# A change to a kernel

A Trainium2 kernel in raw Bass. Each change is traced through the code before it is run; then its result is given, and at the end why.

## The inputs

The reference program's inputs, by name, type and shape:

~~~text
x: float32 [2048, 512]
src: int32 [32768]
dst: int32 [32768]
edge_attr_16: float32 [32768, 16]
edge_attr_64: float32 [32768, 64]
L0_gnn_Wq: float32 [512, 512]
L0_gnn_bq: float32 [512]
L0_gnn_Wk: float32 [512, 512]
L0_gnn_bk: float32 [512]
L0_gnn_Wv: float32 [512, 512]
L0_gnn_bv: float32 [512]
L0_gnn_Wo: float32 [512, 512]
L0_gnn_bo: float32 [512]
L0_gnn_We: float32 [16, 8]
L0_gnn_be: float32 [8]
L0_mix_Wq: float32 [512, 512]
L0_mix_Wk: float32 [512, 512]
L0_mix_Wv: float32 [512, 512]
L0_mix_Wo: float32 [512, 512]
L0_mix_bo: float32 [512]
L0_mix_proj: float32 [266, 64]
L0_ffn_Wq: float32 [512, 512]
L0_ffn_Wgate: float32 [512, 4]
L0_ffn_Wk: float32 [512, 512]
L0_ffn_Wv: float32 [512, 512]
L0_ffn_Wb: float32 [512, 8]
L0_ffn_Wa: float32 [512, 8]
L0_ffn_A_log: float32 [8]
L0_ffn_dt_bias: float32 [8]
L0_ffn_Wg: float32 [512, 512]
L0_ffn_o_norm_weight: float32 [64]
L0_ffn_Wo: float32 [512, 512]
L1_gnn_W_e: float32 [64, 512]
L1_gnn_b_e: float32 [512]
L1_gnn_W1: float32 [512, 1024]
L1_gnn_b1: float32 [1024]
L1_gnn_g1: float32 [1024]
L1_gnn_beta1: float32 [1024]
L1_gnn_W2: float32 [1024, 512]
L1_gnn_b2: float32 [512]
L1_gnn_g2: float32 [512]
L1_gnn_beta2: float32 [512]
L1_gnn_eps: float32 []
L1_mix_W_qkv: float32 [1536, 512]
L1_mix_W_proj: float32 [512, 512]
L1_mix_b_proj: float32 [512]
L1_ffn_gate_weight: float32 [1, 512, 8]
L1_ffn_experts: float32 [8, 512, 512]
~~~

## The kernel

This version passes the check below. Parts that the changes do not touch are left out, as marked.

~~~python
import numpy as np
import concourse.bass as bass
from concourse import mybir
from contextlib import ExitStack
F32 = mybir.dt.float32
I32 = mybir.dt.int32
F32H = mybir.dt.float32r
BF16 = mybir.dt.bfloat16
ALU = mybir.AluOpType
AF = mybir.ActivationFunctionType
AX = mybir.AxisListType
P = 128
# ... lines 13 to 19 left out
EC = E // P
# ... lines 21 to 23 left out
TG = 2
EG = EC // TG + NT
ET = EG * TG
EB = EC + NT * HALVES * TG
# ... lines 28 to 40 left out
ST = SL // P
FE, CAP = 8, N // 8
EPS_LN = 1e-5
RESET = -8192.0
def constants():
    r = np.arange(P)[:, None]
    c = np.arange(P)[None, :]
    parts = {
# ... lines 49 to 52 left out
        "after": (r > c),
# ... lines 54 to 66 left out
    at, n = {}, 0
    for name, a in parts.items():
        at[name] = (n, a.shape[1])
# ... lines 70 to 74 left out
    def up(self, by=1):
        self.total += by
        return self.sem, by
    def at(self, n):
        return self.sem, self.base + n
    def now(self):
        return self.sem, self.base + self.total
class Signals:
    def __init__(self, nc, ctx):
        self.nc, self.ctx, self.idle, self.n = nc, ctx, {"": [], "hw": [], "sw": []}, 0
    def take(self, kind=""):
        if not self.idle[kind]:
            self.n += 1
            self.idle[kind].append(Signal(self.ctx.enter_context(self.nc.semaphore(f"signal_{kind}{self.n}"))))
        return self.idle[kind].pop(0)
    def several(self, n, kind=""):
        return [self.take(kind) for _ in range(n)]
    def give_back(self, kind, signals):
        for s in signals:
            s.base, s.total = s.base + s.total, 0
            self.idle[kind].append(s)
def in_turn(count, width, phases, gap=0, tail=None):
    live, beside, n, wait = [], [], 0, 0
    while n < count or live or beside:
        wait -= 1
        while n < count and len(live) < width and wait <= 0:
            live.append([n, 0])
# ... lines 102 to 117 left out
def program(nc, I, const_at, out):
# ... lines 119 to 121 left out
    with ctx:
# ... lines 123 to 146 left out
        def tensors(s, stage):
            def sb(name, shape, dt=F32):
                return s.enter_context(nc.sbuf_tensor(f"{stage}_{name}", shape, dt))
# ... lines 150 to 233 left out
        for i, n in enumerate(("src", "dst")):
# ... lines 235 to 248 left out
        def add_offset(first, last):
            part = rec0[:, first:last, 0:H]
            POOL.tensor_tensor(part, part, rep(be[:, :], last - first), ALU.add).then_inc(*offset.up())
# ... lines 252 to 377 left out
        def scalar():
            def edge_bias(j):
                ACT.wait_ge(*biased.at(j + 1))
                ACT.activation(rec0[:, 8 * j:8 * j + 8, 0:H], bank[3 + j % 2][:, 0:64].rearrange("p (a b) -> p a b", b=H),
                               AF.Copy).then_inc(*added.up())
            def norm_move(t):
                ACT.wait_ge(*ln_turned.at(t + 1))
                ACT.activation(xnT[:, :, t * P:(t + 1) * P], bank[6 + t % 2].rearrange("p (c n) -> p c n", c=KC),
                               AF.Copy).then_inc(*ln_moved.up())
            def gather_sums(b):
                ACT.wait_ge(*summed.at(b + 1))
                ACT.activation(sq[:, 4 * b % SQ, :], bank[5], AF.Copy).then_inc(*gathered.up())
            def set_diagonal(b):
                side, m = b // 4, b % 4
                ACT.wait_ge(*sums_turned.at(b + 1))
                ACT.activation(diag[:, side, :, 2 * m:2 * m + 2].rearrange("p (n k) i -> p n k i", n=4),
                               bank[6].rearrange("p (k n c) -> p n k c", k=4, n=4)[:, :, :, 0:2], AF.Copy,
                               scale=-0.5 * dn * dn).then_inc(*diagonal.up())
            for i in range(NF):
# ... lines 397 to 401 left out
                ACT.activation((tK, tQ)[side][:, 4 * nb:4 * nb + 4, m, :], bank[i % 2].rearrange("p (t n) -> p t n", n=P), AF.Copy)
# ... lines 403 to 414 left out
                ACT.activation(eaT[:, i % 2, :], bank[2][:, 0:P], AF.Copy).then_inc(*copied.up())
# ... lines 416 to 423 left out
        def ranks_of(n, part, to):
            b0, ranks = part * NK, bank[7]
# ... lines 426 to 443 left out
            if part > 0:
# ... lines 445 to 529 left out
        (scored, least, v_done, v_free, column, column_min, spread, stab, shifted, scored2, exped, plus, used, held, cx_turned,
# ... lines 531 to 538 left out
        def scatter_edges(rec1, first, last, sc_edge, attr_in, extra_in, ahead, loads=True, place_=place[:, 1, :], extra_=extra, skip=0):
            attr = I["edge_attr_64"].rearrange("(p c) w -> p c w", p=P)
            def load(i):
                at = i % CB * CH
                if i - first >= CB:
                    POOL.wait_ge(*sc_edge[i % CB].at(16 * CH * len(range(first + (i - first) % CB, i, CB))))
# ... lines 545 to 548 left out
            load(first)
            for i in range(first, last):
                if i + 1 < last:
                    load(i + 1)
                POOL.wait_ge(*attr_in[i % CB].at(16 * len(range(first + (i - first) % CB, i + 1, CB))))
                POOL.wait_ge(*extra_in.at(i - first + 1))
                for c in range(i * CH, (i + 1) * CH):
                    ahead(c - first * CH)
# ... lines 557 to 559 left out
        def pool():
# ... lines 561 to 575 left out
            steps = (EC - at) // 2
# ... lines 577 to 579 left out
            def ahead(n):
                if n % 2 == 0:
                    POOL.wait_ge(*q_scored.at(steps + n // 2 + 1))
# ... lines 583 to 587 left out
        def scores(of, t, p, n):
            for i in range(2):
                half = slice(HD * i, HD * (i + 1))
# ... lines 591 to 601 left out
        def tensor():
# ... lines 603 to 646 left out
            def turn_context(p):
                PE.wait_ge(*held.at(p + 1))
# ... lines 649 to 729 left out
        def scalar():
            ACT.wait_ge(*ones_set.at(1))
            for t in range(NT):
# ... lines 733 to 735 left out
                ACT.activation(va[:, t, :, 0:HD], bank[4 + t % 2].rearrange("p (h d) -> p h d", h=H),
                               AF.Copy).then_inc(*v_free.up())
# ... lines 738 to 760 left out
            for n in range(NP + 4):
# ... lines 762 to 764 left out
                if n >= 4 and n % 4 == 1:
                    ACT.wait_ge(*o_turned.at(t + 1))
                    ACT.activation(oT[:, t % 2, :], bank[7], AF.Copy).then_inc(*oT_ready.up())
        def vector():
# ... lines 769 to 783 left out
            def hold(p):
# ... lines 785 to 787 left out
                DVE.tensor_copy(ctx_t[:, :], bank[4 + p % 2][0:HV, :]).then_inc(*held.up())
# ... lines 789 to 871 left out
        PER, SOME = 16, 4
# ... lines 873 to 882 left out
        with ExitStack() as s:
# ... lines 884 to 894 left out
            blocks, groups = EB // SOME, EB // TG
            def by_vector(u):
                return u % 5 == 4
            def sync():
                for g in range(EB // PER):
# ... lines 900 to 902 left out
                    if g == 2:
                        for w_, n in zip((wq, wk, wv, wo), "qkvo"):
                            SP.dma_start(w_[:, :, :], rows(I[f"L0_gnn_W{n}"])).then_inc(*w_in.up(16))
            def tiles_of(b):
                i = b * SOME
                return i // PER, slice(i % PER, i % PER + SOME)
            def scalar():
# ... lines 910 to 916 left out
                for b in range(blocks):
# ... lines 918 to 927 left out
                near(blocks - 1)
# ... lines 929 to 959 left out
            def vector():
# ... lines 961 to 971 left out
                for u in range(groups):
                    if u % 4 == 0:
                        _, starts = nc.values_load_multi_w_load_instructions(
# ... lines 975 to 984 left out
                    if u % 2 == 0 and u // 2 + 3 < blocks:
# ... lines 986 to 992 left out
        with ExitStack() as s:
# ... lines 994 to 1013 left out
            halves = (slice(0, G), slice(G, 2 * G))
# ... lines 1015 to 1022 left out
            def sync():
# ... lines 1024 to 1028 left out
                for _, what, n in sorted(work):
                    if what == "weights":
                        SP.wait_ge(*unit_done.at(8 * NT // 2))
                        for i, w in enumerate("qk"):
# ... lines 1033 to 1043 left out
            def scalar():
# ... lines 1045 to 1061 left out
                for t in range(STEPS):
# ... lines 1063 to 1071 left out
                    if 1 <= t <= NT:
                        ACT.wait_ge(*turned.at(t))
                        for j in range(2):
                            a = ACT.activation(pT[:, 4 * j:4 * j + 4, :].rearrange("p h n -> p (h n)"), A[:, j, :], AF.Copy)
# ... lines 1076 to 1079 left out
                    if 1 <= t <= NT:
                        ACT.wait_ge(*mixed.at(t))
                        ACT.activation(oT[:, :, :].rearrange("p c n -> p (c n)"), main_bank(t - 1), AF.Copy
                                       ).then_inc(*oT_ready.up())
                    if 2 <= t < NT + 2:
                        u = t - 2
                        ACT.wait_ge(*turned1.at(u + 1))
                        ACT.activation(xnT[:, :, u * P:(u + 1) * P], main_bank(u).rearrange("p (c n) -> p c n", c=KC),
                                       AF.Copy).then_inc(*moved1.up())
# ... lines 1089 to 1109 left out
            def tensor():
# ... lines 1111 to 1132 left out
                for t in range(STEPS):
                    g, cols = t // 2, slice(t % 2 * P, (t % 2 + 1) * P)
                    A, B = pairs[(t - 1) % 2], main_bank(t - 1)
                    more = units_from(t)
                    if t < NT:
# ... lines 1138 to 1140 left out
                        for p in range(KC):
                            for i in range(2):
                                half = slice(HD * i, HD * (i + 1))
# ... lines 1144 to 1186 left out
            def vector():
# ... lines 1188 to 1208 left out
                for t in range(STEPS):
# ... lines 1210 to 1214 left out
                    if t < NT:
                        DVE.wait_ge(*scored.at(t + 1))
                        by_parity = sc[:, q, :, :].rearrange("p (k i) (a j) -> p i k a j", i=2, a=HALVES)
                        for i in range(2):
                            got = pairs[q][:, i, :].rearrange("p (k g a j) -> p g k a j", k=KC, g=2, a=HALVES)
                            added_ = bias[:, t, :, :, :].rearrange("p a (k i) j -> p i k a j", i=2)
                            for g, part in enumerate(halves):
                                a = DVE.tensor_tensor(by_parity[part, i], got[part, g], added_[part, i], ALU.add)
# ... lines 1223 to 1229 left out
                    if t < NT:
# ... lines 1231 to 1239 left out
                        for part in halves:
                            a = DVE.tensor_tensor(own[part, q, :, part], sc[part, q, :, :], mid(mx[part, q, 2, :], G), ALU.mult)
# ... lines 1242 to 1273 left out
        with ExitStack() as s:
# ... lines 1275 to 1281 left out
            big = {n: sb(n, [P, EX, NT]) for n in ("lg", "pr", "sel", "w", "prev", "pos", "base", "tot", "first", "tmp",
# ... lines 1283 to 1295 left out
            product, active, squared, summed, variance, inverse, halved, scaled, placed = signals = sig.several(9)
# ... lines 1297 to 1309 left out
            def tensor():
                for n in range(3 * NT):
# ... lines 1312 to 1321 left out
                    a.then_inc(*product.up())
                PE.wait_ge(*wg_in.at(16))
                for t in range(EARLY_GATES):
# ... lines 1325 to 1329 left out
                    a.then_inc(*product.up())
            def scalar():
# ... lines 1332 to 1342 left out
                for t in range(NT):
# ... lines 1344 to 1346 left out
                    for k in range(3):
                        n = 3 * t + k
                        ACT.wait_ge(*product.at(n + 1))
# ... lines 1350 to 1354 left out
                for t in range(EARLY_GATES):
                    n = 3 * NT + t
                    ACT.wait_ge(*product.at(n + 1))
# ... lines 1358 to 1398 left out
            def vector():
# ... lines 1400 to 1432 left out
                for j in range(2):
                    step(DVE.tensor_tensor(V["first"], V["sel"], V["prev"], ALU.mult))
                    if j == 0:
                        step(DVE.tensor_tensor(V["first"], V["sel"], V["first"], ALU.subtract))
                    for k, n in enumerate(("pos", "w", "reset")):
                        step(DVE.tensor_tensor(V["tmp"], V["first"], V[n], ALU.mult))
# ... lines 1439 to 1476 left out
        with ExitStack() as s:
# ... lines 1478 to 1481 left out
            R = 10
            BT = 4
            NBT = ST // BT
            NC = 2 * ST
            MID, MAIN = 17.8, 19.2
            ALONE, TWO, FIRST = 18, 16, 18
            gt = rates_of
            eg = sb("eg", [P, 3, ST, H])
            ep = sb("ep", [P, ST, PR])
            bg = sb("bg", [P, ST, H])
            state = sb("state", [P, 2, PR, HD])
            qk = keep[:, 0:6 * D].rearrange("p (a b d) -> p a b d", a=3, b=2)
            kv = sb("kv", [P, 2, 2, D])
            dec = sb("dec", [P, 2, HG, P])
            rate_half = keep[:, 6 * D:7 * D].rearrange("p (a t h) -> p a t h", a=2, t=ST)
            dec_half = sb("dec_half", [P, 2, HG, P], F32H)
            after_half = sb("after_half", [P, P], F32H)
            mask_bits = sb("mask_bits", [P, 2, P], BF16)
            xg = keep[:, 6 * D:8 * D].rearrange("p (a d) -> p a d", d=D)
            BA = sb("BA", [P, R, H, 2, P])
            more_kq = sb("more_kq", [P, R - 8, 2 * PR * P])
            some_kq = X[:, :, :].rearrange("p (r a) d -> p r (a d)", a=2)
            U = sb("U", [P, 2, H, P])
            Lf = sb("Lf", [P, 2, H, 64])
            Zs = sb("Zs", [P, 2, HG, 32])
            Zb = sb("Zb", [P, 2, HG, 64])
            Bs, Us, Ls = (sb(n, [P, 32, 32]) for n in ("Bs", "Us", "Ls"))
            tmp = sb("tmp", [P, 32, 32])
            kd, r_, w = (sb(n, [P, HG, HD]) for n in ("kd", "r", "w"))
            o = sb("o", [P, 3, HG, HD])
            sol_b, sol_u, sol_l = (scratch(n, (NBT, P, 32 * 32)) for n in ("sol_b", "sol_u", "sol_l"))
            bs_in, b_out, u_out, l_out = dma_once = sig.several(4, "hw")
            qk_in, kv_in = sig.several(3, "hw"), sig.several(2, "hw")
            ul_in = sig.several(2, "hw")
            o_out = sig.several(3, "hw")
            wg_in = sig.take("hw")
            xg_in, gate_out = sig.several(4, "hw"), sig.several(2, "hw")
            gate_done, gate_active = gates = sig.several(2)
            rates, factors, zeroed, gates_set, halved, tables = once = sig.several(6)
            ahead = sig.several(10)
            masked, turned, kq_ready, decay_sum, decay_ready, weighed, gram, BA_ready, kd_ready, low_masked = ahead
            inverse = sig.several(8)
            Z_done, Z_ready, U_done, U_ready, Zb_done, Zb_ready, T_done, T_ready = inverse
            behind = sig.several(9)
            through, r_ready, solved, w_ready, state_sum, attended, state_new, o_first, o_ready = behind
            blocks, blocks_done, L_ready = by_batch = sig.several(3)
            def flat4(ap):
                return ap.rearrange("p h n -> p (h n)")
            def flat(ap):
                return ap[:, :, :].rearrange("p j i -> p (j i)")
            def kq(t):
                r = t % R
                a = some_kq[:, r, :] if r < 8 else more_kq[:, r - 8, :]
                return a.rearrange("p (i k n) -> p i k n", i=PR, k=2)
            def block_rows(table, q, tt, b):
                at = tt * 32 + b * H
                return table[q, at:at + H, :].rearrange("h (j i) -> j h i", j=32)
            plan = []
            def fronts(n):
                if n < FIRST:
                    return (("mask", -1.3), ("turn", -0.9), ("kq", -0.8), ("low mask", -0.65), ("decay", -0.4), ("exp", -0.3),
                            ("weigh", -0.2), ("gram", 0.21), ("BA", 0.72))
                return (("mask", -0.45), ("turn", -0.35), ("kq", -0.25), ("low mask", 0.17), ("gram", 0.22), ("decay", 0.25),
                        ("exp", 0.35), ("weigh", 0.45), ("BA", 0.72))
            for n in range(NC):
                for what, at in (*fronts(n), ("Z", MID - 0.1), ("Z copy", MID), ("U", MID + 0.25), ("U copy", MID + 0.35),
                                 ("Zb and T", MID + 0.41), ("Zb copy", MID + 0.45), ("T copy", MID + 1.46),
                                 ("kd", MAIN - 0.3), ("through", MAIN), ("r", MAIN + 0.15), ("solve", MAIN + 0.35),
                                 ("w", MAIN + 0.5), ("sums", MAIN + 0.6), ("state", MAIN + 0.75), ("o", MAIN + 0.85),
                                 ("store", MAIN + 1.0)):
                    plan.append((n + at, what, n))
            plan.append((NC + MID + 0.41, "Zb and T", NC))
            for t in range(ST):
                plan.append((2 * t - 3.0, "load qk", t))
                plan.append((2 * t + 1.8, "B out", t))
                plan.append((2 * t + (16.6 if t >= 2 else 13.6 + 0.4 * t), "UL in", t))
                plan.append((2 * t + MAIN - 2.6, "load kv", t))
                if t >= ST - R and t % R < 8:
                    plan.append((2 * t + 1 + MAIN + 0.1, "X in", t))
            for q in range(NBT):
# ... lines 1562 to 1574 stand in the diff
            for t in range(NT - EARLY_GATES):
                plan.append((max(NC + 0.4, after_all + each * (t - 2.2)), "gate in", t))
            for t in range(NT - EARLY_GATES - LATE_GATES):
                for c in range(KC):
                    plan.append((after_all + each * (t + c / KC), "gate", (t, c)))
                plan.append((after_all + each * (t + 1.3), "gate out", t))
            wg = qk[:, 0:2, :, :].rearrange("p a b d -> p (a b) d")
            def gram_banks(n):
                return bank[6:8] if n < TWO and n % 2 else bank[1:3]
            def turn_bank(n):
                return bank[4 + n % 2] if n < ALONE else bank[0]
            def gate_rows_in(t):
                return xg[:, t % 2, :] if t % 4 < 2 else qk[:, 2, t % 2, :]
            plan.sort(key=lambda x: x[0])
            def places(n):
                t, g = n // 2, n % 2
                return t, g, slice(g * HG, (g + 1) * HG), bank[4 + 2 * g], bank[5 + 2 * g]
            def sync():
                for _, what, n in plan:
                    if what == "load qk":
                        if n >= 3:
                            SP.wait_ge(*turned.at(2 * (n - 3) + 2))
                        SP.dma_start(qk[:, n % 3, :, :], slot_qkv[n * P:(n + 1) * P, 0:2 * D].rearrange("p (a d) -> p a d", a=2)
                                     ).then_inc(*qk_in[n % 3].up(16))
                    if what == "load kv":
                        if n >= 2:
                            SP.wait_ge(*kd_ready.at(2 * (n - 2) + 2))
                            SP.wait_ge(*r_ready.at(2 * (n - 2) + 2))
                        SP.dma_start(kv[:, n % 2, :, :], slot_qkv[n * P:(n + 1) * P, D:3 * D].rearrange("p (a d) -> p a d", a=2)
                                     ).then_inc(*kv_in[n % 2].up(16))
                    if what == "B out":
                        SP.wait_ge(*BA_ready.at(2 * n + 2))
                        for b in range(4):
                            part = slice(32 * b, 32 * b + 32)
                            SP.dma_start(block_rows(sol_b, n // BT, n % BT, b), BA[part, n % R, :, 0, part]
                                         ).then_inc(*b_out.up(16))
                    if what == "B in":
                        SP.wait_ge(*b_out.at(16 * 4 * BT * (n + 1)))
                        if n >= 1:
                            SP.wait_ge(*blocks_done.at(n))
                        SP.dma_start(flat(Bs), sol_b[n]).then_inc(*bs_in.up(16))
                    if what == "blocks out":
                        SP.wait_ge(*blocks_done.at(n + 1))
                        SP.dma_start(sol_u[n], flat(Us)).then_inc(*u_out.up(16))
                        SP.wait_ge(*L_ready.at(n + 1))
                        SP.dma_start(sol_l[n], flat(Ls)).then_inc(*l_out.up(16))
                    if what == "UL in":
                        q, tt, at = n // BT, n % BT, n % 2
                        SP.wait_ge(*u_out.at(16 * (q + 1)))
                        if n >= 2:
                            SP.wait_ge(*solved.at(2 * (n - 2) + 2))
                        else:
                            SP.wait_ge(*zeroed.at(3))
                        for b in range(4):
                            part = slice(32 * b, 32 * b + 32)
                            SP.dma_start(U[part, at, :, part], block_rows(sol_u, q, tt, b)).then_inc(*ul_in[at].up(16))
                        SP.wait_ge(*l_out.at(16 * (q + 1)))
                        for b in range(3):
                            half = slice(32 * (b % 2), 32 * (b % 2) + 32)
                            SP.dma_start(Lf[32 * b:32 * b + 32, at, :, half], block_rows(sol_l, q, tt, b)).then_inc(*ul_in[at].up(16))
                    if what == "X in":
                        SP.wait_ge(*through.at(2 * n + 2))
                        two = slice(2 * (n % R), 2 * (n % R) + 2)
                        SP.dma_start(X[:, two, :], x_rows.rearrange("p (t d) -> p t d", d=D)[:, two, :]
                                     ).then_inc(*x_back[n % R].up(16))
                    if what == "gate weights":
                        SP.wait_ge(*turned.at(NC))
                        SP.dma_start(wg, rows(I["L0_ffn_Wg"])).then_inc(*wg_in.up(16))
                    if what == "gate in":
                        if n >= 4:
                            SP.wait_ge(*gate_done.at(n - 3))
                        if n == 0:
                            SP.wait_ge(*decay_sum.at(NC))
                        SP.dma_start(gate_rows_in(n), xnT_tiles[EARLY_GATES + n]).then_inc(*xg_in[n % 4].up(16))
                    if what == "gate out":
                        SP.wait_ge(*gate_active.at(n + 1))
                        tile_rows = slice((EARLY_GATES + n) * P, (EARLY_GATES + n + 1) * P)
                        SP.dma_start(gate_rows[tile_rows, :], flat4(dec[:, n % 2, :, :])).then_inc(*gate_out[n % 2].up(16))
                    if what == "store":
                        t, g = n // 2, n % 2
                        SP.wait_ge(*o_ready.at(n + 1))
                        SP.dma_start(slot_out[t * P:(t + 1) * P, g * W:(g + 1) * W], flat4(o[:, n % 3, :, :])
                                     ).then_inc(*o_out[n % 3].up(16))
            def pool():
                POOL.memset(state[:, :, :, :], 0.0).then_inc(*zeroed.up())
                POOL.memset(U[:, :, :, :], 0.0).then_inc(*zeroed.up())
                POOL.memset(Lf[:, :, :, :], 0.0).then_inc(*zeroed.up())
                POOL.tensor_copy(after_half[:, :], const("after"))
                POOL.tensor_copy(mask_bits[:, 0, :], ident)
                POOL.tensor_copy(mask_bits[:, 1, :], const("outside")).then_inc(*tables.up())
                POOL.wait_ge(*rates_in.at(16))
                POOL.tensor_copy(rate_half[:, 0, :, :].bitcast(F32H), gt[:, :, H:2 * H]).then_inc(*halved.up())
                POOL.wait_ge(*halved.at(1))
                POOL.tensor_tensor(rate_half[:, 1, :, :], gt[:, :, H:2 * H], rate_half[:, 0, :, :],
                                   ALU.subtract).then_inc(*halved.up())
                POOL.wait_ge(*halved.at(2))
                for _, what, n in plan:
                    if what == "mask":
                        t, g, hs, MA, MB = places(n)
                        if n >= 1:
                            POOL.wait_ge(*decay_sum.at(n))
                        POOL.tensor_tensor(dec_half[:, 0, :, :], rep(const("upto"), HG), mid(rate_half[:, 0, t, hs], P),
                                           ALU.mult).then_inc(*masked.up())
                    if what == "weigh":
                        t, g, hs, MA, MB = places(n)
                        POOL.wait_ge(*decay_ready.at(n + 1))
                        POOL.tensor_tensor(dec[:, n % 2, :, :], dec[:, n % 2, :, :], mid(gt[:, t, hs], P),
                                           ALU.mult).then_inc(*weighed.up())
                    if what == "kd":
                        t, g, hs, MA, MB = places(n)
                        POOL.wait_ge(*kv_in[t % 2].at(16 * (t // 2 + 1)))
                        if n == 0:
                            POOL.wait_ge(*gates_set.at(1))
                        if n >= 1:
                            POOL.wait_ge(*state_sum.at(n))
                        POOL.tensor_tensor(kd[:, :, :], kv[:, t % 2, 0, g * W:(g + 1) * W].rearrange("p (h d) -> p h d", d=HD),
                                           mid(bg[:, t, hs], HD), ALU.mult).then_inc(*kd_ready.up())
            def scalar():
                for i in range(3):
                    ACT.wait_ge(*rates.at(i + 1))
# ... lines 1695 to 1704 stand in the diff
                        if n >= 2:
                            ACT.wait_ge(*gate_out[n % 2].at(16 * (n // 2)))
                        else:
                            ACT.wait_ge(*BA_ready.at(NC))
                        ACT.activation(flat4(dec[:, n % 2, :, :]), bank[1 + n % 2], AF.Silu).then_inc(*gate_active.up())
                        continue
                    if what not in ("kq", "low mask", "exp", "Z copy", "U copy", "Zb copy", "T copy", "w"):
                        continue
                    t, g, hs, MA, MB = places(n)
                    if what == "kq":
                        ACT.wait_ge(*turned.at(n + 1))
                        if t >= R:
                            ACT.wait_ge(*through.at(n - 2 * R + 1))
                        ACT.activation(kq(t)[:, 2 * g:2 * g + 2, :, :], turn_bank(n).rearrange("p (i k n) -> p i k n", i=2, k=2),
                                       AF.Copy).then_inc(*kq_ready.up())
                    if what == "low mask":
                        if n == 0:
                            ACT.wait_ge(*halved.at(2))
                        else:
                            ACT.wait_ge(*decay_sum.at(n))
                        for i, h in enumerate(range(g * HG, (g + 1) * HG)):
                            a = ACT.activation(dec_half[:, 1, i, :], const("upto"), AF.Copy, scale=rate_half[:, 1, t, h:h + 1])
                        a.then_inc(*low_masked.up())
                    if what == "exp":
                        ACT.wait_ge(*decay_sum.at(n + 1))
                        if n >= 2:
                            ACT.wait_ge(*BA_ready.at(n - 1))
                        ACT.activation(flat4(dec[:, n % 2, :, :]), bank[0][:, :], AF.Exp).then_inc(*decay_ready.up())
                    if what == "Z copy":
                        ACT.wait_ge(*Z_done.at(n + 1))
                        ACT.activation(flat4(Zs[32:64, n % 2, :, :]), bank[3][32:64, 0:P], AF.Copy)
                        ACT.activation(flat4(Zs[96:128, n % 2, :, :]), bank[3][96:128, 0:P], AF.Copy).then_inc(*Z_ready.up())
                    if what == "U copy":
                        ACT.wait_ge(*U_done.at(n + 1))
                        for to, src in ((U[0:32, t % 2, hs, 32:64], bank[3][0:32, 0:P]),
                                        (U[64:96, t % 2, hs, 96:128], bank[3][64:96, 0:P]),
                                        (Lf[32:64, t % 2, hs, 0:32], bank[3][32:64, P:2 * P])):
                            a = ACT.activation(to, src.rearrange("p (h n) -> p h n", h=HG), AF.Copy, scale=-1.0)
                        a.then_inc(*U_ready.up())
                    if what == "Zb copy":
                        ACT.wait_ge(*Zb_done.at(n + 1))
                        ACT.activation(flat4(Zb[64:128, n % 2, :, :]), bank[3][64:128, 256:512], AF.Copy).then_inc(*Zb_ready.up())
                    if what == "T copy":
                        ACT.wait_ge(*T_done.at(n + 1))
                        ACT.activation(U[0:64, t % 2, hs, 64:128], bank[3][0:64, 256:512].rearrange("p (h n) -> p h n", h=HG),
                                       AF.Copy, scale=-1.0).then_inc(*T_ready.up())
                    if what == "w":
                        ACT.wait_ge(*solved.at(n + 1))
                        if n >= 1:
                            ACT.wait_ge(*attended.at(n))
                        ACT.activation(flat4(w[:, :, :]), MA[:, 256:512], AF.Copy, scale=-1.0).then_inc(*w_ready.up())
            def tensor():
                PE.wait_ge(*rates_in.at(16))
                for i, c in enumerate(("upto", "ones", "after")):
                    PE.matmul(bank[i][:, 0:ST * H], const(c), gt[:, :, H:2 * H], start=True, stop=True).then_inc(*rates.up())
                PE.wait_ge(*factors.at(3))
                for _, what, n in plan:
                    if what == "gate":
                        t, c = n
                        if t == 0 and c == 0:
                            PE.wait_ge(*wg_in.at(16))
                            PE.wait_ge(*BA_ready.at(NC))
                        if c == 0:
                            PE.wait_ge(*xg_in[t % 4].at(16 * (t // 4 + 1)))
                            if t >= 2:
                                PE.wait_ge(*gate_active.at(t - 1))
                        a = PE.matmul(bank[1 + t % 2], gate_rows_in(t)[:, c * P:(c + 1) * P], wg[:, c, :], start=c == 0,
                                      stop=c == KC - 1)
                        if c == KC - 1:
                            a.then_inc(*gate_done.up())
                    if what not in ("turn", "decay", "gram", "Z", "U", "Zb and T", "through", "solve", "sums"):
                        continue
                    if what == "Zb and T":
                        if n < NC:
                            PE.wait_ge(*U_ready.at(n + 1))
                        if n >= 1:
                            PE.wait_ge(*Zb_ready.at(n))
                        if n >= 2:
                            PE.wait_ge(*T_ready.at(n - 1))
                        for i in range(HG):
                            if n < NC:
# ... lines 1786 to 1802 left out
                    ends = ((slice(0, 64), MA), (slice(64, 128), MB))
# ... lines 1804 to 1828 left out
                    if what == "gram":
# ... lines 1830 to 1834 left out
                        for i in range(2):
                            for e, half in enumerate((slice(0, 64), slice(64, 128))):
# ... lines 1837 to 1840 left out
                    if what == "Z":
# ... lines 1842 to 1844 left out
                        for i, h in enumerate(heads):
# ... lines 1846 to 1850 left out
                    if what == "U":
# ... lines 1852 to 1854 left out
                        for i, h in enumerate(heads):
# ... lines 1856 to 1876 left out
                    if what == "solve":
                        PE.wait_ge(*T_ready.at(n + 1))
                        PE.wait_ge(*o_first.at(n + 1))
                        for i, h in enumerate(heads):
# ... lines 1881 to 1884 left out
                    if what == "sums":
# ... lines 1886 to 1892 left out
                        for i, h in enumerate(heads):
# ... lines 1894 to 1897 left out
            def vector():
# ... lines 1899 to 1903 left out
                for _, what, n in plan:
                    if what == "blocks set":
                        DVE.wait_ge(*bs_in.at(16 * (n + 1)))
                        if n >= 1:
                            DVE.wait_ge(*u_out.at(16 * n))
                            DVE.wait_ge(*L_ready.at(n))
                        DVE.tensor_scalar(flat(Us), flat(Bs), -1.0, None, ALU.mult).then_inc(*blocks.up())
                        DVE.wait_ge(*blocks.now())
                        DVE.memset(flat(Us)[:, 0:32 * 32:33], 1.0).then_inc(*blocks.up())
                    if what == "block product":
                        q, k = n
                        DVE.wait_ge(*blocks.now())
                        DVE.tensor_tensor(tmp[:, 0:k, k + 1:32], Bs[:, 0:k, k:k + 1].broadcast_to([P, k, 31 - k]),
                                          Us[:, k:k + 1, k + 1:32].broadcast_to([P, k, 31 - k]), ALU.mult).then_inc(*blocks.up())
                    if what == "block update":
                        q, k = n
                        DVE.wait_ge(*blocks.now())
                        a = DVE.tensor_tensor(Us[:, 0:k, k + 1:32], Us[:, 0:k, k + 1:32], tmp[:, 0:k, k + 1:32], ALU.subtract)
                        if k > 1:
                            a.then_inc(*blocks.up())
                        else:
                            a.then_inc(*blocks_done.up())
# ... lines 1926 to 1939 left out
                    if what == "r":
# ... lines 1941 to 1944 left out
                        for i, h in enumerate(heads):
# ... lines 1946 to 1986 left out
        with ExitStack() as s:
# ... lines 1988 to 2008 left out
            for t in range(NT):
                for what, at in (("gather", -2.5), ("weigh", -0.9), ("mix", 0.0), ("square", 0.1), ("reduce", 0.22), ("pow", 0.3),
# ... lines 2011 to 2013 left out
                    plan.append((t + at, what, t))
# ... lines 2015 to 2017 left out
            def sync():
# ... lines 2019 to 2027 left out
                for _, what, t in plan:
# ... lines 2029 to 2043 left out
            def pool():
                for _, what, t in plan:
# ... lines 2046 to 2080 left out
            def tensor():
# ... lines 2082 to 2086 left out
                for _, what, t in plan:
# ... lines 2088 to 2134 left out
            def scalar():
# ... lines 2136 to 2142 left out
                for _, what, t in plan:
# ... lines 2144 to 2149 left out
                    if what == "oT":
# ... lines 2151 to 2153 left out
                        ACT.activation(oT[:, t % 2, :], bank[0], AF.Copy).then_inc(*oT_ready.up())
                    if what == "begin":
# ... lines 2156 to 2158 left out
                        ACT.activation(acc[:, t, :], xn[:, t % 2, :], AF.Copy, scale=epsr[:, 0:1]).then_inc(*begun.up())
                    if what == "xnT":
                        ACT.wait_ge(*turned.at(t + 1))
                        ACT.activation(xnT[:, :, t * P:(t + 1) * P], bank[2].rearrange("p (c n) -> p c n", c=KC),
                                       AF.Copy).then_inc(*moved.up())
                    if what == "v":
# ... lines 2165 to 2169 left out
                        ACT.activation(va[:, t % 2, :, 0:HD], bank[4].rearrange("p (h d) -> p h d", h=H),
                                       AF.Copy).then_inc(*v_ready.up())
            def vector():
                DVE.wait_ge(*eps_in.at(16))
                DVE.tensor_scalar(epsr[:, :], epsr[:, :], 1.0, None, ALU.add).then_inc(*eps_set.up())
                for _, what, t in plan:
# ... lines 2176 to 2222 left out
                for p_ in range(KC):
                    for j in range(2):
                        half, at = slice(j * HD, (j + 1) * HD), (p_ % 2 * 2 + j) * HV
# ... lines 2226 to 2236 left out
        with ExitStack() as s:
# ... lines 2238 to 2245 left out
            (offset, q_done, q_ready, product, plus, inverse, normed, o_turned, oT_ready, projected,
             ended) = signals = sig.several(11)
            plan = []
            for i in range(NT):
                plan.append((i - 8 if i < 4 else i - 3.75, "Q", i))
                plan.append((i - 7.5 if i < 4 else i - 3.4, "q", i))
            for t in range(NT):
                for what, at in (("product", 0.0), ("o", 0.25), ("turn", 1.1), ("oT", 1.2), ("project", 1.5), ("add", 1.95)):
                    plan.append((t + at, what, t))
# ... lines 2255 to 2268 left out
            def pool():
# ... lines 2270 to 2272 left out
                def ahead(n):
                    k = n // 4
                    if n % 4 == 0:
                        POOL.tensor_tensor(X[:, k, :], X[:, k, :], bo[:, :], ALU.add).then_inc(*offset.up())
                        POOL.wait_ge(*(q_done.at(2 * k + 2) if k < 2 else product.at(k - 1)))
# ... lines 2278 to 2281 left out
            def tensor():
                PE.wait_ge(*late_in.at(32))
                for _, what, t in plan:
# ... lines 2285 to 2292 left out
                    if what == "product":
# ... lines 2294 to 2300 left out
                        a.then_inc(*product.up())
# ... lines 2302 to 2315 left out
            def scalar():
                for _, what, t in plan:
                    if what == "oT":
# ... lines 2319 to 2321 left out
                        ACT.activation(oT[:, t % 2, :], bank[6], AF.Copy).then_inc(*oT_ready.up())
            def vector():
                for _, what, t in plan:
                    if what == "q":
                        g, m = t // 4, t % 4
                        DVE.wait_ge(*q_done.at(t + 1))
                        if g >= 2:
                            DVE.wait_ge(*product.at(4 * (g - 1)))
                        DVE.tensor_scalar(qT[:, g % 2, m, :], bank[t % 2], 0.0, HD ** -0.5, ALU.max, ALU.add).then_inc(*q_ready.up())
                    if what == "o":
                        DVE.wait_ge(*product.at(t + 1))
# ... lines 2333 to 2358 left out
        with ExitStack() as s:
# ... lines 2360 to 2375 left out
            for n in range(EG):
                for what, at in (("gather", -3.9), ("turn", -3.05), ("eT", -2.9), ("edge", -2.15), ("raw", -1.8), ("relu", -1.25),
                                 ("sum", 0.0), ("add", 0.6)):
                    plan.append((n + at, what, n))
                if in_halves(n):
                    plan.append((n - 0.7, "low", n))
                if n % 2 == 0:
                    plan.append((n - 2.2, "hot", n // 2))
                if n % HALF == 0:
                    plan.append((n - 3.0, "pack", n // HALF))
            plan.sort(key=lambda x: x[0])
            def sync():
                for j in range(2):
                    SP.dma_start(we[64 * j:64 * j + 64, :], I["L1_gnn_W_e"]).then_inc(*we_in.up(16))
                for g in range(3, EG // HALF):
# ... lines 2391 to 2396 left out
                    if g == 4:
                        SP.dma_start(w1[:, :, :], rows(I["L1_gnn_W1"])).then_inc(*w1_in.up(16))
                        with nc.allow_non_contiguous_dma(reason="small columns"):
                            for i, (n, w) in enumerate((("b1", 8), ("g1", 8), ("beta1", 8), ("b2", 4), ("g2", 4), ("beta2", 4))):
                                SP.dma_start(vec[:, i, 0:w], I["L1_gnn_" + n].rearrange("(c p) -> p c", p=P)).then_inc(*vec_in.up(16))
                        SP.dma_start(wg[:, :, :], rows(I["L1_ffn_gate_weight"][0])).then_inc(*wg_in.up(16))
            def pool():
                for _, what, n in plan:
# ... lines 2405 to 2414 left out
            def tensor():
                PE.wait_ge(*we_in.at(32))
                for _, what, n in plan:
# ... lines 2418 to 2425 left out
                    if what == "edge":
                        PE.wait_ge(*copied.at(n + 1))
                        for j in range(2):
                            half = slice(64 * j, 64 * j + 64)
# ... lines 2430 to 2449 left out
            def scalar():
                for _, what, n in plan:
                    q = n % 3
                    if what == "pack":
# ... lines 2454 to 2456 left out
                        ACT.activation(att[:, n % 2, :, :].rearrange("p h (j w) -> p (h j) w", j=2), rec[:, n % 3, :, 0:64],
                                       AF.Copy).then_inc(*packed.up())
                    if what == "eT":
# ... lines 2460 to 2462 left out
                        ACT.activation(eT[:, q, :], bank[2 + 2 * q][:, 0:P], AF.Copy).then_inc(*copied.up())
# ... lines 2464 to 2471 left out
            def vector():
                for _, what, n in plan:
                    q = n % 3
                    if what == "hot":
                        i = SOME * n
                        g, ks = i // PER, slice(i % PER, i % PER + SOME)
# ... lines 2478 to 2494 left out
                    if what == "add":
                        if n % 4 == 0:
                            _, starts = nc.values_load_multi_w_load_instructions(
# ... lines 2498 to 2521 left out
        product, biased, stats, aggregated, variance, inverse, own, factors, activated = layers = [sig.several(2) for _ in range(9)]
# ... lines 2523 to 2536 left out
        def weights(x):
# ... lines 2538 to 2540 left out
            elif x < 6:
                SP.wait_ge(*product[0].at(2 * KC * NB))
            else:
                SP.wait_ge(*product[1].at(KC * NB))
# ... lines 2545 to 2561 left out
        def columns(nb):
            return slice(nb * 512, (nb + 1) * 512)
        def moved(t):
            return (by_act, by_dve)[t % 2].at(t // 2 + 1)
        def tensor():
# ... lines 2567 to 2576 left out
            for i in range(2 * KC * NB):
# ... lines 2578 to 2586 left out
                a.then_inc(*product[0].up())
# ... lines 2588 to 2617 left out
            for nb in range(NB):
                PE.wait_ge(*activated[0].at(2 * KC + nb))
                second(0, nb, 2 * KC - 1).then_inc(*product[1].up())
            for m in range(1, KC):
                for nb in range(NB):
# ... lines 2623 to 2625 left out
                    a.then_inc(*product[1].up())
# ... lines 2627 to 2653 left out
        def scalar():
            for t in range(0, NT, 2):
                ACT.wait_ge(*turned.at(t + 1))
                ACT.activation(hT[:, :, t * P:(t + 1) * P], bank[4 + t % 4].rearrange("p (c n) -> p c n", c=KC),
                               AF.Copy).then_inc(*by_act.up())
            ACT.wait_ge(*vec_in.at(96))
            for i in range(2):
                def activate(m, part=slice(0, N)):
                    ACT.wait_ge(*factors[i].at(m + 1))
                    ACT.activation(dst[i][:, m, part], dst[i][:, m, part], AF.Silu, bias=mv[i][:, m, 0:1],
                                   scale=mv[i][:, m, 1:2]).then_inc(*activated[i].up())
                for n in range(outs[i] * NB):
                    m, nb = n // NB, n % NB
                    ACT.wait_ge(*product[i].at(n + 1))
# ... lines 2668 to 2673 left out
            def hold_logits(i):
                ACT.wait_ge(*logits.at(i + 1))
                ACT.activation(lgT[:, columns(i)], bank[6][0:FE, :], AF.Copy).then_inc(*logits_held.up())
            for t in range(NT):
# ... lines 2678 to 2680 left out
                ACT.activation(xnT[:, t // 4 % 2, :, t % 4 * P:(t % 4 + 1) * P],
                               bank[4 + t % 2].rearrange("p (c n) -> p c n", c=KC), AF.Copy).then_inc(*moved3.up())
# ... lines 2683 to 2751 left out
        with ExitStack() as s:
            sb = tensors(s, "sink")
            tables = spare[:, 28 * D:30 * D].rearrange("p (i e t) -> p i e t", e=FE, t=NT)
            V = {n: tables[:, i, :, :] for i, n in enumerate(("g", "sel", "later", "pos", "base", "tot", "win", "tmp"))}
# ... lines 2756 to 2759 left out
            held = sb("held", [P, 2, 4, FE])
# ... lines 2761 to 2771 left out
            turned, xT_ready, product, ye_ready = of_experts = sig.several(4)
# ... lines 2773 to 2797 left out
            def tensor():
# ... lines 2799 to 2823 left out
                for t in range(NT):
# ... lines 2825 to 2832 left out
                    a.then_inc(*product.up())
                    if t + 2 < NT:
                        turn(t + 2)
            def scalar():
                ACT.wait_ge(*xn_kept.now())
                for t in range(NT):
                    ACT.wait_ge(*turned.at(t + 1))
                    if t >= 4:
                        ACT.wait_ge(*product.at(t - 3))
                    ACT.activation(xT[:, t % 4, :], bank[t % 2], AF.Copy).then_inc(*xT_ready.up())
# ... lines 2843 to 2848 left out
            def vector():
# ... lines 2850 to 2857 left out
                step(DVE.memset(held[:, 0, 0, :], 0.0))
                for i in range(ROUNDS):
                    now, after = held[:, i % 2, :, :], held[:, (i + 1) % 2, 0, :]
# ... lines 2861 to 2871 left out
                    step(DVE.tensor_reduce(after, now.rearrange("p j e -> p e j"), AX.X, ALU.max))
                least = held[:, ROUNDS % 2, 0, :]
# ... lines 2874 to 2912 left out
                for t in range(NT):
                    DVE.wait_ge(*product.at(t + 1))
# ... lines 2915 to 2945 left out
~~~

## The check

Each version is built for the chip and then run in the instruction-level simulator with its race detector on. The run must end, and the outputs must be finite and agree with the reference within bounds. A version can fail by a data race, a semaphore race, a deadlock, NaN or inf, wrong values, a read of memory that it has not written, or a refusal by the build. The simulator fills memory that was never written with NaN and refuses most reads of bytes that still belong to an earlier tile.

## Change 1, to the kernel above

~~~diff
--- before.py
+++ after.py
@@ -1562,13 +1562,21 @@
                 first = 2 * BT * (q + 1)
                 plan.append((first + 0.3, "B in", q))
                 plan.append((first + 1.05, "blocks set", q))
+                steps = []
                 for k in range(30, 0, -1):
                     at = 0.75 + (7.3 if q else 3.0) * (31 - k) / 31
                     part = at - int(at)
-                    part = part + 0.5 if part < 0.18 else 0.76 + 0.66 * (part - 0.18)
-                    plan.append((first + int(at) + part, "block product", (q, k)))
-                    plan.append((first + int(at) + (0.745 if q and part < 0.7 else part), "block update", (q, k)))
-                plan.append((first + (8.23 if q else 5.19), "L copy", q))
+                    if q:
+                        part = 0.5 + 0.6 * part if part < 0.32 else 0.76 + 0.65 * (part - 0.32)
+                    else:
+                        part = part + 0.5 if part < 0.18 else 0.76 + 0.66 * (part - 0.18)
+                    steps.append((k, int(at) + part))
+                for (k, at), (_, after) in zip(steps, steps[1:] + [(0, NC)]):
+                    held = int(at) + 0.745
+                    plan.append((first + at, "block product", (q, k)))
+                    plan.append((first + (held if q and at < held < after else at), "block update", (q, k)))
+                for n, at in enumerate((3.27, 5.27, 7.27, 8.23) if q else (2.27, 3.27, 4.27, 5.19)):
+                    plan.append((first + at, "L copy", (q, n)))
                 plan.append((first + (8.24 if q else 5.2), "blocks out", q))
             after_all, each = NC + 1.3, 1.9
             plan.append((NC - 0.6, "gate weights", 0))
@@ -1695,10 +1703,17 @@
                     ACT.activation(eg[:, i, :, :].rearrange("p t h -> p (t h)"), bank[i][:, 0:ST * H], AF.Exp).then_inc(*factors.up())
                 for _, what, n in plan:
                     if what == "L copy":
-                        ACT.wait_ge(*blocks_done.at(n + 1))
-                        if n >= 1:
-                            ACT.wait_ge(*l_out.at(16 * n))
-                        ACT.activation(Ls[:, :, :], Us[:, :, :].rearrange("p j i -> p i j"), AF.Copy).then_inc(*L_ready.up())
+                        q, part = n
+                        final = slice(24 - 8 * part, 32 - 8 * part)
+                        if part < 3:
+                            ACT.wait_ge(*blocks.at(61 * q + 2 + 2 * (6 + 8 * part)))
+                        else:
+                            ACT.wait_ge(*blocks_done.at(q + 1))
+                        if q >= 1 and part == 0:
+                            ACT.wait_ge(*l_out.at(16 * q))
+                        a = ACT.activation(Ls[:, :, final], Us[:, final, :].rearrange("p j i -> p i j"), AF.Copy)
+                        if part == 3:
+                            a.then_inc(*L_ready.up())
                         continue
                     if what == "gate out":
                         ACT.wait_ge(*gate_done.at(n + 1))
~~~

### Trace

1. The diff, in order.
 - Hunk 1 gathers the times of the 30 steps in `steps`. It remaps the fraction for `q >= 1` and moves some "block update" entries to `held = int(at) + 0.745`. It also splits "L copy" into four entries keyed `(q, n)`. Only plan order is altered; the names `steps`, `held`, `after` and `part` are set.
 - Hunk 2 copies `Us` rows into `Ls` columns in four slices of 8, waits on `blocks` counts or `blocks_done`, waits for `l_out` on part 0 only, and raises `L_ready` on part 3 only.

2. Sizes first, because the sentinel `(0, NC)` matters. `rate_half = keep[:, 6 * D:7 * D].rearrange("p (a t h) -> p a t h", a=2, t=ST)` must hold `H` values in its last dim, since it is written from `gt[:, :, H:2 * H]`. The context, `U` and `bank` views split 512 columns as H = 8 by HD = 64, so D = 512 = 2 * ST * 8. That gives ST = 32, NC = 64 and NBT = 8, so `q` runs 0 to 7.

3. Do the `blocks` counts match? "blocks set" raises 2. Each k from 30 to 2 raises 2 (product and update), and k = 1 raises 1 plus `blocks_done`. The total is 2 + 58 + 1 = 61 per batch, matching `61 * q`. Part 0 waits for 2 + 12 = 14, which is the update of k = 25. Part 1 waits for 30, the update of k = 17. Part 2 waits for 46, the update of k = 9. All these increments are DVE's, in queue order, so the counts are sound.

4. Are the copied rows final at those counts? The update writes `Us[:, 0:k, k + 1:32]`. Part 0 reads rows 24 to 31: k = 25 writes rows 0 to 24, and k = 24 writes rows 0 to 23. Part 1 reads 16 to 23, last written by k = 17. Part 2 reads 8 to 15, last written by k = 9. Part 3 reads 0 to 7 after `blocks_done`. Later products only read row k, so there is no overlap with a write.

5. Are the copy's shapes and its buffer reuse right? `Ls[:, :, final]` is [P, 32, 8], and `Us[:, final, :]` turned to "p i j" is [P, 32, 8]. The operands are fp32 in SBUF on ScalarE with three dims, partitions from dim 0. Part 0's wait on `l_out.at(16 * q)` comes before every overwrite of `Ls`, because ACT issues in order. "blocks set" waits `L_ready.at(n)` before it overwrites `Us`. `L_ready` is raised by the last of four ACT instructions, and the Trainium skill's PSUM page calls the ScalarE queue strict FIFO, with engine-attached updates firing on completion. That part closes.

6. Plan order for q = 0: updates share the product's key, appended after it, and the sort is stable. Part 0 needs k = 25: 0.75 + 0.581 = 1.331, mapped to 1.86, before 2.27. Part 1 needs k = 17: 2.105 to 2.605, before 3.27. Part 2 needs k = 9: 2.879 to 3.22, before 4.27. Part 3 needs k = 1: 3.653 to 4.07, before 5.19. Every producer precedes its consumer.

7. Plan order for q >= 1, first and middle trips.
 - k = 30: 0.75 + 0.235 = 0.985, mapped to 0.76 + 0.65 * 0.665 = 1.192. Its `held` is 1.745, but k = 29 is 1.221, mapped to 1.633, so the update stays at 1.192.
 - k = 25: 2.163, mapped to 2.598. `held` is 2.745 and `after` is 2.811, so the update goes to 2.745, still before the copy at 3.27.
 - k = 17: 4.047, mapped to 4.528. `after` is about 4.669, so the update stays, before 5.27.
 - k = 9: 5.931, mapped to 6.157. `after` is about 6.600, so it stays, before 7.27.
 A moved update always lies between its product and the next product, so DVE's own sequence is intact.

8. Last trip, k = 1: 0.75 + 7.3 * 30 / 31 = 7.8145. The fraction 0.8145 becomes 0.76 + 0.65 * 0.4945 = 1.081, so `at` is 8.081. Now `int(at)` is 8 and `held` is 8.745. The partner is `(0, NC)`, so `after` is 64, and `at < held < after` is true. The update, which alone raises `blocks_done`, goes to `first + 8.745`. The fourth "L copy" stands at `first + 8.23`. The old code tested the fraction before the carry (`part < 0.7`, with part = 1.179), so its update stayed at 8.179.

9. Does that inversion only delay, or does it close a cycle? Take q = 1: `first` = 16. ACT at 24.23 executes `ACT.wait_ge(*blocks_done.at(q + 1))`, that is 2, and its queue stops. DVE must reach key 24.745 to raise it. For n = 24 (>= FIRST = 18), `fronts` puts "exp" at 24.35, "weigh" at 24.45 and "BA" at 24.72. ACT's "exp" for n = 24 lies behind the blocked copy. POOL's "weigh" has `POOL.wait_ge(*decay_ready.at(n + 1))`, 25, which only that "exp" raises. DVE's "BA" for n = 24 comes before 24.745.

10. DVE's "BA" body is in the lines left out. The printed lines still bound it: "exp" waits `BA_ready.at(n - 1)` before rewriting `dec[:, n % 2]`, so BA consumes `dec`, and `weighed` is raised only by the Pool product into that same `dec`. No printed ACT, PE, SP or later Pool line waits on `weighed`, so BA needs it, or else would read `dec` unordered. The cycle is ACT copy (1, 3) -> DVE update k = 1 -> DVE BA 24 -> POOL weigh 24 -> ACT exp 24 -> ACT copy (1, 3).

11. Can some order escape? Each engine's stream follows the one sorted plan, and the queues do not reorder around a wait. `blocks_done` has no other printed source. q = 0 is untouched, because its `q` test is false. "blocks out" at 24.24 also stalls SP behind `blocks_done.at(2)`, which adds to the stall.

12. Are the reused names harmful? `held` was a signal of an earlier stage, and the sink stage already rebinds it. `after` and `steps` are plain plan locals. Nothing printed in this stage reads them otherwise.

13. Weighing: the counts, slices and reuse guards hold, and no race or illegal operand was found. The sentinel `(0, NC)` pushes the last update of every batch from q = 1 behind the copy that waits for it, with a BA in between that depends on ACT. This should happen on every schedule, so the run is forecast to stop in the delta stage around chunk 24, as a deadlock. What remains uncertain is the unprinted BA wait.

Verdict before the run: it deadlocks (chance of passing: 4 in 100).

### Result

The version deadlocked.

~~~text
DeadlockException: Deadlock detected!
simulate(): machine quiescent with 10 timeline(s) still parked — deadlock:
  Core 0: DVE is stuck at I-23148 (EventSemaphore, just before kernel.py:1951): signal_42 (Sem141) is 27 and must be >= 28. PL I-15558 (TensorTensor, kernel.py:1689) would add 1, but PL is stuck at it; 56 more instructions would add to it.
  Core 0: SP is stuck at I-14717 (DMACopy, kernel.py:1626): signal_65 (Sem164) is 33 and must be >= 34. PE I-34407 (Matmult, kernel.py:2600) would add 1, but comes 5724 instructions after I-18397, where PE is stuck; 38 more instructions would add to it.
  Core 0: ACT is stuck at I-16246 (Activation, kernel.py:1714): signal_65 (Sem164) is 33 and must be >= 34. DVE I-23152 (TensorTensor, kernel.py:1936) would add 1, but comes 3 instructions after I-23148, where DVE is stuck; 38 more instructions would add to it.
  Core 0: PE is stuck at I-18397 (EventSemaphore, just before kernel.py:1897): signal_54 (Sem153) is 22 and must be >= 23. ACT I-16250 (Activation, kernel.py:1764) would add 1, but comes 2 instructions after I-16246, where ACT is stuck; 202 more instructions would add to it.
  Core 0: PL is stuck a
~~~

## Trying a fix

Steps 8 to 10 found it. ACT at 1714 and SP at 1626 wait for signal_65, `blocks_done`, 34; DVE's update at 1936 lies behind I-23148, which needs signal_42, `weighed`, 28 from Pool's 1689. PE at 1897 needs ACT's 1764. Pool's line is cut.

~~~diff
--- before.py
+++ after.py
@@ -1572,5 +1572,5 @@
                         part = part + 0.5 if part < 0.18 else 0.76 + 0.66 * (part - 0.18)
                     steps.append((k, int(at) + part))
-                for (k, at), (_, after) in zip(steps, steps[1:] + [(0, NC)]):
+                for (k, at), (_, after) in zip(steps, steps[1:] + [(0, 0)]):
                     held = int(at) + 0.745
                     plan.append((first + at, "block product", (q, k)))
~~~

With `after` 0, `at < held < after` is false for k = 1, so its update stays at 8.081, behind its product and before the copy at 8.23 and the store at 8.24. All other entries are unchanged; the three earlier copies follow their updates at 2.745, 4.528 and 6.157. Counts and space do not change. A fault hidden behind the deadlock, in the sliced copies or in left-out lines, is the remaining risk and weighs little. Chance of passing: 93 in 100.

The patched version passed the check.

The run confirms that the ring is gone and that no second fault stood behind it in this check; the patched version was not run on a chip. The patch cures the fault: only the last update of each batch from q = 1 moves, from 8.745 to 8.081. The other held updates and the four slices stay, so nothing of the change is given up. Excluding k = 1 in the condition for `held` would do the same.

## Why change 1 failed

The deciding rule is in the code: every engine walks the one sorted plan and blocks at its waits, so the instruction that raises a signal may not be planned behind its waiter when work ahead of it on its own engine depends, directly or through other engines, on work that stands behind the waiter. Before the change the test `part < 0.7` kept the k = 1 update at 8.179, ahead of the single copy at 8.23. On a chip the same semaphore waits would never be met, so a hang would follow (not run).

The trace in hindsight. Step 8 decided it, and steps 9 and 10 named the ring, which the message shows up to Pool's cut line. Recounting 61 per batch, the thresholds 14, 30 and 46, and the keys 2.745, 4.528, 6.157 and 8.179 confirms them.

One clause of step 13 is too wide: the copy and the late update have a "BA" between them only for q = 1 to 5, since the last "BA" is n = 63, at 63.72, and the copies of q = 6 and 7 stand at 64.23 and 72.23. The verdict does not rest on it. In step 2, `U` is [P, 2, H, P], so it is no view of 512 columns as 8 by 64; the sizes found there do not need it.

Step 10 rested on left-out lines for BA's wait. The message settles that DVE waits, shortly before the update, for the `weigh` product. Pool's own wait on `decay_ready` rests on the code. Step 11's SP stall at "blocks out" is confirmed too. The patched version passed with the counts, slices and reuse guards of steps 3 to 5 as they were.

To carry over. When a change re-times entries of a plan that several in-order engines share, compute the last trip with its sentinel. Check that the instruction raising a signal keeps a key below its waiter, or that nothing ahead of it on its own engine depends, directly or through other engines, on work behind the waiter.
